# A change to a kernel

A Trainium2 kernel in raw Bass. Each change is traced through the code before it is run; then its result is given, and at the end why.

## The inputs

The reference program's inputs, by name, type and shape:

~~~text
L0_attn_x: float32 [2, 1024, 512]
L0_attn_Wq: float32 [512, 512]
L0_attn_bq: float32 [512]
L0_attn_Wk: float32 [512, 16]
L0_attn_bk: float32 [16]
L0_attn_Wv: float32 [512, 16]
L0_attn_bv: float32 [16]
L0_attn_Wo: float32 [512, 512]
L0_attn_bo: float32 [512]
L0_ffn_w_gate_up: float32 [2752, 512]
L0_ffn_w_down: float32 [512, 1376]
L1_attn_Wq: float32 [512, 512]
L1_attn_Wk: float32 [512, 128]
L1_attn_Wv: float32 [512, 128]
L1_attn_Wo: float32 [512, 512]
L1_ffn_W_base: float32 [512, 512]
L1_ffn_b_base: float32 [512]
L1_ffn_W_router: float32 [8, 512]
L1_ffn_lora_A: float32 [8, 16, 512]
L1_ffn_lora_B: float32 [8, 512, 16]
~~~

## The kernel

This version passes the check below. Parts that the changes do not touch are left out, as marked.

~~~python
from contextlib import ExitStack
import concourse.bass as bass
from concourse import mybir
ALU = mybir.AluOpType
ACT = mybir.ActivationFunctionType
BF16 = mybir.dt.bfloat16
F32 = mybir.dt.float32
F32R = mybir.dt.float32r
U32 = mybir.dt.uint32
AX_X = mybir.AxisListType.X
P = 128
B, N, D = 2, 1024, 512
T = B * N
TT = T // P
KC = D // P
CH = 512
NCH = T // CH
H, DH = 32, 16
HG = 4
NG = H // HG
KT = N // P
QC = N // CH
TPC = CH // P
F = 1376
FT = -(-F // P)
E, R = 8, 16
W_SLOTS = 3
ROUNDS = [list(range(j, min(j + W_SLOTS, FT))) for j in range(0, FT, W_SLOTS)]
# ... lines 29 to 31 left out
SLOTS = 3
GROUPS = B * NG
# ... lines 34 to 40 stand in the diff
M_DMAS = [4, 2]
OFFSET = [0, 1]
MROWS = 2
HALF = P // 2
XN_RING = [8, TT]
NX = TPC * HG
MAX_END = [1.0, 0.95]
LAST_MAX_END = [0.42, 0.0]
AHEAD = [6, NX]
FIRST_PROJ = [7, 2]
STEPS_PER_QUAD = 3
O_BYTES = 128
T_BANKS = (0, 1, 2, 7)
def width_f(j):
    return min(P, F - j * P)
def main_items(causal, qc):
    kts = TPC * (qc + 1) if causal else KT
    return [(kt, h, max(0, kt - TPC * qc) * P if causal else 0) for kt in range(kts) for h in range(HG)]
def weight_views(t, j):
    w = width_f(j)
    gu = KC * 2 * P
# ... lines 62 to 82 stand in the diff
    return tiles[0:6] + norms[2] + tiles[6:9] + norms[3] + tiles[9:TT]
def build(nc, x, wq0, bq0, wk0, bk0, wv0, bv0, wo0, bo0, wgu, wdn, wq1, wk1, wv1, wo1,
          wbase, bbase, wrt, la, lb, rcos, rsin, out):
    ctx = ExitStack()
    with ctx:
# ... lines 88 to 91 left out
        qparts = [nc.dram_tensor(f"qparts{l}", [B * H, PARTS[l] * DH, N], (F32, BF16)[l], kind="Internal").ap() for l in (0, 1)]
        kparts = [nc.dram_tensor(f"kparts{l}", [B * kv, PARTS[l] * DH, N], (F32, BF16)[l], kind="Internal").ap()
                  for l, kv in ((0, 1), (1, NG))]
        acc = sb("acc", [P, TT, D])
        xnT = sb("xnT", [P, KC, T])
# ... lines 97 to 101 left out
        bias_o = sb("bias_o", [P, D])
# ... lines 103 to 106 left out
        sel = sb("sel", [P, 4, P])
# ... lines 108 to 115 left out
        with ExitStack() as own:
            def fb(name, shape, dt=F32):
                return own.enter_context(nc.sbuf_tensor(name, shape, dt))
            GU = KC * 2 * P
            w_hi = fb("w_hi", [P, W_SLOTS, GU + D], F32R)
            w_lo = fb("w_lo", [P, W_SLOTS, GU + D], F32R)
            h_hi = fb("h_hi", [P, 2, CH], F32R)
            h_lo = fb("h_lo", [P, 2, CH], F32R)
            w_raw = fb("w_raw", [P, 2, GU + D])
            x_hi = fb("x_hi", [P, 2, KC, CH], F32R)
            x_lo = fb("x_lo", [P, 2, KC, CH], F32R)
            xn0 = fb("xn0", [P, XN_RING[0], D])
            sil = xn0[:, 0:2, :]
            hid = xn0[:, 2:4, :]
        NQ = KC + 1
        SLOT = HG * N // 2 + N
        PROJECTION = NQ * (2 + PARTS[0]) * CH + 2 * N
        with ExitStack() as own:
            fb("below_slots", [P, PROJECTION])
# ... lines 135 to 151 left out
        def region(cols, dt=F32, parts=P):
            a = used[0]
            used[0] += cols
            assert used[0] <= AR, used[0]
            v = arena[0:parts, a:a + cols]
            return v if dt == F32 else v.bitcast(dt)
        used[0] = XN1
        xn = [[xn0[:, i, :] for i in range(XN_RING[0])], [region(D) for _ in range(XN_RING[1])]]
        res = xn[1][0:8]
        used[0] = 0
        w_base = region(KC * D).rearrange("p (k f) -> p k f", k=KC)
        w_ar = region(KC * (E * R + E)).rearrange("p (k f) -> p k f", k=KC)
        w_lb = region(D)
        hl = region(TT * (E * R + E)).rearrange("p (t f) -> p t f", t=TT)
        hw = region(TT * E * R).rearrange("p (t f) -> p t f", t=TT)
# ... lines 167 to 178 left out
        gate = region(TT * E).rearrange("p (t f) -> p t f", t=TT)
# ... lines 180 to 193 left out
        inv = region(NCH * P).rearrange("p (c q) -> p c q", c=NCH)
# ... lines 195 to 212 left out
        def bank(i, n=1):
            return ps[:, i * CH:(i + n) * CH]
        def sems(l):
            names = (
                     "eps_done sqrt_done xn_ready xn_T xnT_ready acc_biased q_ready q32_ready rope_done hi_done rest_ready mid_done "
                     "lo_done p_masked v_ready v_done v_slot_ready s_ready p_ready pv_done o_copied x_ready "
# ... lines 219 to 225 stand in the diff
            S["q_out"] = [sem(f"q_out{m}_{l}") for m in range(NQ)]
            S["slot_in"] = [sem(f"slot_in{u}_{l}") for u in range(SLOTS)]
            S["m_in"] = [sem(f"m_in{c}_{l}") for c in range(QC)]
            S["o_out"] = [sem(f"o_out{c}_{l}") for c in range(QC)]
            S["raw_in"] = [sem(f"raw_in{i}_{l}") for i in range(2 - 2 * l)]
            S["stored"] = [sem(f"stored{i}_{l}") for i in range(8 * l)]
# ... lines 232 to 236 left out
        x_in = [sem(f"x_in{g}") for g in range(NCH)]
        rope_in = sem("rope_in")
        bias_in = [sem("bias_in0"), sem("bias_in1")]
# ... lines 240 to 245 left out
        KVW = [DH, NG * DH]
        V_STEPS = [NCH, TT]
        per_group = [sum(len(main_items(l == 1, c)) for c in range(QC)) for l in (0, 1)]
        group_quads = [n // HG for n in per_group]
# ... lines 250 to 256 stand in the diff
                sp.dma_start(w_o[:, :, :], (wo0, wo1)[l].rearrange("(k p) n -> p k n", p=P)).then_inc(L[l]["wo_in"], 16)
            def load_projections(l):
# ... lines 259 to 271 left out
            def load_ffn0(js):
                S = L[0]
                for j in js:
                    w = width_f(j)
                    raw = w_raw[:, j % 2, :]
                    gu = raw[:, 0:GU].rearrange("p (k g c) -> p k g c", k=KC, g=2)
                    if j >= 2:
                        sp.wait_ge(S["w_ready"], j - 1)
                    for g in range(2):
                        sp.dma_start(gu[:, :, g, 0:w], wgu[:, g * F + j * P:g * F + j * P + w].rearrange("(k p) n -> p k n", p=P)).then_inc(S["raw_in"][j % 2], 16)
                    sp.dma_start(raw[0:w, GU:GU + D], wdn[j * P:j * P + w, :]).then_inc(S["raw_in"][j % 2], 16)
# ... lines 283 to 357 left out
            def attention(l):
# ... lines 359 to 370 left out
                for n in range(GROUPS):
# ... lines 372 to 376 left out
                    store_o(l, n, 0)
                    if n < GROUPS - 1:
# ... lines 379 to 394 stand in the diff
                    sp.wait_ge(L[0]["o_copied"], GROUPS * QC + 1)
                    load_ffn1()
# ... lines 397 to 407 left out
        def _(pool):
# ... lines 409 to 418 left out
            pool.memset(sel[:, :, :], 0.0).then_inc(sel_made, 1)
            for k in range(KC):
                pool.wait_ge(sel_made, k + 1)
                g = sel[:, :, :].rearrange("p a (g d) -> p a g d", d=DH)
                pool.affine_select(out=g, in_=g, compare_op=ALU.not_equal, fill=1.0, base=-32 * k,
                                   pattern=[[-1, 4], [-4, P // DH], [0, DH]], channel_multiplier=1).then_inc(sel_made, 1)
            pool.iota(iota8u[:, :], pattern=[[1, E]], base=0, channel_multiplier=0).then_inc(iota_done, 1)
            pool.wait_ge(iota_done, 1)
# ... lines 427 to 436 stand in the diff
                        pool.memset(k_slot1[u][ROWS[1]:ROWS[1] + MROWS, :], 1.0).then_inc(S["v_slot_ready"], 1)
                    else:
# ... lines 439 to 441 left out
                pool.wait_ge(S["lo_done"], NCH * NQ)
# ... lines 443 to 446 left out
                def low(c):
                    pool.wait_ge(S["xo_hi_done"], KC * (c + 1))
                    pool.tensor_tensor(xo_lo[:, c % 2, :, :], xnT[:, :, c * CH:(c + 1) * CH], xo_hi[:, c % 2, :, :].bitcast(F32),
                                       ALU.subtract).then_inc(S["xo_ready"], 1)
# ... lines 451 to 456 stand in the diff
                        if (n, c) == (GROUPS - 2, 1):
                            low(0)
# ... lines 459 to 475 left out
        def _(act):
            for l in (0, 1):
                S = L[l]
                def deviation(l, g):
                    act.wait_ge(L[l]["eps_done"], g + 1)
                    act.activation(std[:, g * TPC:(g + 1) * TPC], var[:, g * TPC:(g + 1) * TPC], ACT.Sqrt).then_inc(L[l]["sqrt_done"], 1)
# ... lines 482 to 488 stand in the diff
                        act.wait_ge(S["hl_ready"], t + 1)
                        act.activation(hl[:, t, :], bank(3 + t % 4)[:, 0:E * R + E], ACT.Copy).then_inc(S["hl_sb"], 1)
                if l == 1:
# ... lines 492 to 495 left out
                    copy_T(2)
                    deviation(1, 3)
                    copy_hl(0)
# ... lines 499 to 528 stand in the diff
                    for t in range(TT):
                        act.wait_ge(S["hwT_ready"], t + 1)
                        act.activation(hwT[:, t, :], bank(t % 2)[:, 0:P], ACT.Copy).then_inc(S["hwT_sb"], 1)
                if l == 0:
                    act.wait_ge(S["wp_in"], 16 * 6)
                def high(i, src, bias):
                    c, m = divmod(i, NQ)
                    rows = DH if (m == KC and l == 0) else P
                    if c:
                        act.wait_ge(S["q_out"][m], c * (16 * PARTS[l]))
                    dst = part1[m][0:rows, 0, :] if l else part0[m][0:rows, 0, :]
# ... lines 540 to 547 left out
                for i in range(NCH * NQ):
                    c, m = divmod(i, NQ)
                    rows = 2 * DH if (m == KC and l == 0) else P
# ... lines 551 to 623 left out
        def _(dve):
# ... lines 625 to 630 left out
            def moments(l, g):
                S = L[l]
                ts = range(g * TPC, (g + 1) * TPC)
                q = slice(g * TPC, (g + 1) * TPC)
                for t in ts:
                    chained(dve.bn_stats(stats[:, t, :], acc[:, t, :]))
                wait_chain()
                for t in ts:
                    chained(dve.bn_aggr(mv[:, t, :], stats[:, t, :]))
                wait_chain()
                dve.tensor_scalar(var[:, q], mv[:, q, 1], EPS, None, ALU.add).then_inc(S["eps_done"], 1)
            def normalise(l, g):
                S = L[l]
                ts = range(g * TPC, (g + 1) * TPC)
                q = slice(g * TPC, (g + 1) * TPC)
                dve.wait_ge(S["sqrt_done"], g + 1)
                chained(dve.reciprocal(rstd[:, q], std[:, q]))
                wait_chain()
                chained(dve.tensor_tensor(nwt[:, q], rstd[:, q], rstd[:, q], ALU.mult))
                wait_chain()
                chained(dve.tensor_tensor(std[:, q], nwt[:, q], var[:, q], ALU.mult))
                wait_chain()
                chained(dve.tensor_scalar(nwt[:, q], std[:, q], -0.5, 1.5, ALU.mult, ALU.add))
                wait_chain()
                chained(dve.tensor_tensor(std[:, q], rstd[:, q], nwt[:, q], ALU.mult))
                wait_chain()
                for t in ts:
                    if t >= XN_RING[l]:
# ... lines 659 to 707 stand in the diff
                    for t in range(TT):
                        dve.wait_ge(S["hl_sb"], t + 1)
# ... lines 710 to 712 left out
                    dve.tensor_tensor(gap, top[:, :, 1], top[:, :, 0], ALU.subtract).then_inc(S["gap_done"], 1)
# ... lines 714 to 732 left out
                    for t in range(TT):
                        dve.tensor_scalar(gate1[:, t, :], iota8[:, :], topf[:, t, 0:1], wt1[:, t:t + 1], ALU.is_equal, ALU.mult).then_inc(dve_chain, 1)
                        made[0] += 1
                        dve.tensor_scalar(gate2[:, t, :], iota8[:, :], topf[:, t, 1:2], wt2[:, t:t + 1], ALU.is_equal, ALU.mult).then_inc(dve_chain, 1)
                        made[0] += 1
                    dve.wait_ge(dve_chain, made[0])
                    dve.tensor_tensor(gate, gate1, gate2, ALU.add).then_inc(dve_chain, 1)
                    made[0] += 1
                    dve.wait_ge(dve_chain, made[0])
                    for t in range(TT):
                        g = gate[:, t, :].rearrange("p (e o) -> p e o", o=1).to_broadcast([P, E, R])
# ... lines 744 to 750 stand in the diff
                    dve.wait_ge(rope_in, 32)
                def take_v(c):
                    dve.wait_ge(S["v_ready"], c + 1)
                    src = bank(5 + c % 3)[:, 0:2 * DH * TPC].rearrange("p (t d) -> p t d", t=TPC)
                    k0 = c % QC * TPC
                    dve.tensor_copy(v_all[:, c // QC, k0:k0 + TPC, 0:DH], src[:, :, DH:2 * DH]).then_inc(S["v_done"], 1)
# ... lines 757 to 766 left out
                def lower(i):
                    m = i % NQ
                    rows = DH if m == KC else P
# ... lines 770 to 797 left out
                if l == 0:
                    take_v(NCH - 1)
                def maximum(j, n, c, qt, h):
# ... lines 801 to 808 stand in the diff
                                          AX_X, ALU.max).then_inc(S["x_done"], 1)
# ... lines 810 to 815 left out
                    dve.tensor_scalar(negm[c][0:NX, 0, :], mt, -1.0, None, ALU.mult).then_inc(S["mhi_done"], 1)
# ... lines 817 to 820 left out
                    dve.sem_inc(S["x_done"], 1)
# ... lines 822 to 826 left out
                for n, block_ in enumerate(max_blocks()):
                    if n == GROUPS - 4:
                        invert(0, QC, NG)
                    for item in block_:
                        maximum(done, *item)
                        done += 1
                ring = tail_ring()
# ... lines 834 to 840 stand in the diff
                    dve.wait_ge(S["xo_hi_done"], KC * (c + 1))
                    dve.tensor_tensor(xo_lo[:, c % 2, :, :], xnT[:, :, c * CH:(c + 1) * CH], xo_hi[:, c % 2, :, :].bitcast(F32),
                                      ALU.subtract).then_inc(S["xo_ready"], 1)
# ... lines 844 to 849 stand in the diff
                        else:
                            if t >= 8:
                                dve.wait_ge(S["stored"][t % 8], 16)
                            dve.tensor_tensor(res[t % 8], acc[:, t, :], src, ALU.add).then_inc(S["y2_evac"], 1)
                def chunk_moments(g):
                    if l == 0:
                        dve.wait_ge(S["y2_evac"], (g + 1) * TPC)
# ... lines 857 to 883 left out
        def _(pe):
# ... lines 885 to 889 left out
            for l in (0, 1):
# ... lines 891 to 923 stand in the diff
                            pe.wait_ge(S["w_ready"], j + 1)
                            pe.wait_ge(S["hid_done"], base + max(1, n))
                            for g in range(2):
                                for k in range(KC):
                                    f0 = (2 * k + g) * P
# ... lines 929 to 941 stand in the diff
                            pe.wait_ge(S["xnT_ready"], t + 1)
# ... lines 943 to 946 left out
                            for k in range(KC):
                                last = pe.matmul(bank(3 + t % 4)[:, 0:E * R + E], xnT[:, k, t * P:(t + 1) * P], w_ar[:, k, :],
# ... lines 949 to 969 left out
                    for t in range(TT):
# ... lines 971 to 973 left out
                        pe.transpose(bank(t % 2)[:, 0:P], hw[:, t, :], ident[:, :]).then_inc(S["hwT_ready"], 1)
# ... lines 975 to 977 left out
                            base_product(t + 3)
# ... lines 979 to 985 stand in the diff
                def transpose_v(c):
# ... lines 987 to 989 left out
                    for t in range(TPC):
                        last = pe.transpose(bank(5 + c % 3)[:, 2 * DH * t:2 * DH * (t + 1)], q32[KC][0:2 * DH, t * P:(t + 1) * P],
                                            ident[0:2 * DH, 0:2 * DH])
                    last.then_inc(S["v_ready"], 1)
                for c in range(NCH):
# ... lines 995 to 1000 stand in the diff
                            last = pe.matmul(bank(m)[0:wide, :], w, xnT[:, k, c * CH:(c + 1) * CH],
                                             start=(k == 0), stop=(k == KC - 1))
                        last.then_inc(S["q_ready"], 1)
# ... lines 1004 to 1007 left out
                for t in range(TT if l else 0):
                    if t >= 3:
                        pe.wait_ge(S["v_done"], t - 2)
                    for k in range(KC):
                        last = pe.matmul(bank(5 + t % 3)[:, 0:kw], xnT[:, k, t * P:(t + 1) * P], w_kv[:, k, kw:2 * kw],
                                         start=(k == 0), stop=(k == KC - 1))
                    last.then_inc(S["v_ready"], 1)
                pe.wait_ge(S["v_done"], V_STEPS[l])
                pe.wait_ge(S["q32_ready"], NCH * NQ)
                causal = l == 1
                items = [main_items(causal, c) for c in range(QC)]
# ... lines 1019 to 1029 stand in the diff
                    if r >= 4:
                        kind, c, i = ring[r - 4]
                        if kind == "tile":
                            pe.wait_ge(S["y2_evac"], i + 1)
# ... lines 1034 to 1051 stand in the diff
                        pe.wait_ge(S["xo_ready"], c + 1)
                        pe.wait_ge(S["x_done"], items_in_all)
# ... lines 1054 to 1061 stand in the diff
                def max_piece(j, n, c, qt, h, k0, k1, w):
                    dst = bank(3 + 2 * (j % 2), 2)
# ... lines 1064 to 1070 stand in the diff
                    if qt is None:
                        pe.transpose(dst[0:NX, 0:P], maxes[c], ident[:, :]).then_inc(S["x_ready"], 1)
                        return
                    u = n % SLOTS
                    if causal:
                        last = pe.matmul(dst[:, k0:k1], q_slot1[u][0:ROWS[1], c, h, qt * P:(qt + 1) * P], k_slot1[u][0:ROWS[1], k0:k1],
                                         start=True, stop=k1 < w)
                        if k1 == w:
                            last = pe.matmul(dst[:, w - P:w], identb[:, :], mask_qk[:, :], start=False, stop=True)
                    else:
                        r = row0(h)
                        last = pe.matmul(dst[:, k0:k1], q_slot[u][r:r + ROWS[0], c, h % 2, qt * P:(qt + 1) * P].bitcast(F32R),
                                         k_slot[u][r:r + ROWS[0], k0:k1].bitcast(F32R), start=True, stop=True, tile_position=(r, 0))
                    if k1 == w:
                        last.then_inc(S["x_ready"], 1)
                def pieces(n, lo, hi):
                    r = []
                    for e, item in enumerate(blocks[n]):
                        if lo <= e < hi:
                            w = 1 if item[2] is None else max_width(causal, item[1], item[2])
                            r += [(starts[n] + e,) + item + (k0, min(w, k0 + CH), w) for k0 in range(0, w, CH)]
                    return r
# ... lines 1093 to 1099 stand in the diff
                        before += c if k1 == w else 0
                    return [OFFSET[l] + a * MAX_END[l] * group_items / max(1, before) for a in at]
# ... lines 1102 to 1105 left out
                def attend():
# ... lines 1107 to 1109 left out
                    def pv_quad():
# ... lines 1111 to 1114 left out
                        for idx, _, n, c, kt, h, q0, nkt in quad:
                            if kt == 0 and h == 0:
                                pe.wait_ge(S["o_copied"], n * QC + c + 1)
                            mm = pe.matmul(bank(7)[32 * h:32 * h + DH + 1, q0:CH], v_slot[n % SLOTS][:, kt, :], prob[idx % P_RING][:, q0:CH],
# ... lines 1119 to 1174 left out
def kernel(**inputs):
# ... lines 1176 to 1200 left out
    for name, a in laid.items():
        arrays[f"in_{name}"] = a
        args.append(nc.dram_tensor(f"in_{name}", a.shape, _mybir.dt.from_np(a.dtype), kind="ExternalInput").ap())
    args.append(nc.dram_tensor("out_0", (T, D), F32, kind="ExternalOutput").ap())
# ... lines 1205 to 1207 left out
~~~

## The check

Each version is built for the chip and then run in the instruction-level simulator with its race detector on. The run must end, and the outputs must be finite and agree with the reference within bounds. A version can fail by a data race, a semaphore race, a deadlock, NaN or inf, wrong values, a read of memory that it has not written, or a refusal by the build. The simulator fills memory that was never written with NaN and refuses most reads of bytes that still belong to an earlier tile.

## Change 1, to the kernel above

~~~diff
--- before.py
+++ after.py
@@ -34,7 +34,7 @@
 SP_RING, PQ = 3, 2
 P_RING = PQ * HG
 BURST_AT = 3
-COPY_AT = 5
+COPY_AT = 3
 HI_LAG = 2
 PARTS = [2, 3]
 ROWS = [3 * DH, 6 * DH]
@@ -62,21 +62,27 @@
     return (t[:, 0:gu].rearrange("p (q c) -> p q c", c=P)[:, :, 0:w], t[0:w, gu:gu + D])
 def row0(h):
     return HALF * (h // 2)
+NORMS = [(None, c, None, k) for c in range(QC) for k in (0, 2)]
 def max_blocks():
     heads = (2, 0, 3, 1)
     blocks = []
     for n in range(B * NG):
         r = [[(n, c, qt, h) for qt in range(TPC) for h in heads] for c in range(QC)]
         before = [(n - 1, 1, None, None)] if n else []
-        norms = [(None, c, None, k) for c in range(QC) for k in range(KC)] if n == GROUPS - 2 else []
-        blocks.append(r[0][:2] + before + norms + r[0][2:] + r[1][:2] + [(n, 0, None, None)] + r[1][2:])
+        first = r[0]
+        if n == GROUPS - 2:
+            first = first[:2]
+            for i, norm in enumerate(NORMS):
+                first = first + r[0][2 + 3 * i:5 + 3 * i] + [norm]
+            first = first + r[0][2 + 3 * len(NORMS):]
+        blocks.append(first[:2] + before + first[2:] + r[1][:2] + [(n, 0, None, None)] + r[1][2:])
     blocks[-1].append((B * NG - 1, 1, None, None))
     return blocks
 def max_width(causal, qc, qt):
     return (TPC * qc + qt + 1) * P if causal else N
 def norms_through():
     items = [item for block in max_blocks() for item in block]
-    return items.index((None, QC - 1, None, KC - 1)) + 1
+    return items.index(NORMS[-1]) + 1
 def tail_ring():
     norms = [[("norm", c, k) for k in range(KC)] for c in range(NCH)]
     tiles = [("tile", t // TPC, t) for t in range(TT)]
@@ -219,7 +225,7 @@
                      "x_done mhi_done m_ready inv_ready norm_ready on_ready y2_ready y2_evac wo_hi_done "
                      "wo_ready xo_hi_done xo_ready ").split()
             names += ((
-                     "gu_ready silu_done prod_done hhi_done hid_done whi_done w_ready xhi_done xc_ready y_ready "
+                     "gu_ready silu_done prod_done hhi_done hid_done whi_done w_ready xhi_done xc_ready slot_free y_ready "
                      "y_evac ").split(), (
                      "hl_ready hl_sb gap_done egap_done hw_done hwT_ready hwT_sb b_ready b_evac ").split())[l]
             S = {n: sem(f"{n}_{l}") for n in names}
@@ -250,7 +256,7 @@
         block = ctx.enter_context(nc.Block())
         @block.sync
         def _(sp):
-            for g in range(NCH):
+            def load_x(g):
                 sp.dma_start(acc[:, g * TPC:(g + 1) * TPC, :],
                              x[g * CH:(g + 1) * CH, :].rearrange("(t p) d -> p t d", p=P)).then_inc(x_in[g], 16)
             def load_output_weight(l):
@@ -379,16 +385,20 @@
                         max_rows(l, v, 0, (n + 1) * QC)
                     store_o(l, n, 1)
                     if l == 0 and n == 2:
-                        sp.wait_ge(S["acc_biased"], TT)
-                        sp.dma_start(bias_o[:, :], bbase.partition_broadcast(P)).then_inc(bias_in[1], 16)
                         sp.wait_ge(S["q_ready"], NCH * NQ)
                         load_projections(1)
                     if l == 0 and n == GROUPS - 4:
                         sp.wait_ge(S["wo_ready"], 1)
                         load_output_weight(1)
-            load_ffn0(range(0, 2))
+                        sp.wait_ge(S["acc_biased"], TT)
+                        sp.dma_start(bias_o[:, :], bbase.partition_broadcast(P)).then_inc(bias_in[1], 16)
+            for g in range(NCH):
+                load_x(g)
+                if g < W_SLOTS:
+                    load_ffn0([g])
+            load_ffn0(range(W_SLOTS, W_SLOTS + 2))
             load_projections(0)
-            load_ffn0(range(2, FT))
+            load_ffn0(range(W_SLOTS + 2, FT))
             for l in (0, 1):
                 S = L[l]
                 if l == 1:
@@ -427,10 +437,6 @@
             pool.tensor_copy(iota8[:, :], iota8u[:, :]).then_inc(iota_done, 1)
             for l in (0, 1):
                 S = L[l]
-                pool.wait_ge(bias_in[l], 16)
-                for t in range(TT):
-                    pool.wait_ge(S["xn_ready"], t + 1)
-                    pool.tensor_tensor(acc[:, t, :], acc[:, t, :], bias_o[:, :], ALU.add).then_inc(S["acc_biased"], 1)
                 pool.wait_ge(S["lo_done"], NQ)
                 for u in range(SLOTS):
                     if l:
@@ -451,6 +457,12 @@
                 at = 0
                 for n in range(GROUPS):
                     for c in range(QC):
+                        if c == 1 and 1 <= n <= TT // 2:
+                            if n == 1:
+                                pool.wait_ge(bias_in[l], 16)
+                                pool.wait_ge(S["b_evac"] if l else S["y_evac"], TT if l else TT * len(ROUNDS) + 1)
+                            for t in (2 * n - 2, 2 * n - 1):
+                                pool.tensor_tensor(acc[:, t, :], acc[:, t, :], bias_o[:, :], ALU.add).then_inc(S["acc_biased"], 1)
                         if (n, c) == (GROUPS - 5, 0):
                             pool.wait_ge(S["wo_hi_done"], KC)
                             pool.tensor_tensor(wo_lo[:, :, :], w_o[:, :, :], wo_hi[:, :, :].bitcast(F32), ALU.subtract).then_inc(S["wo_ready"], 1)
@@ -482,7 +494,7 @@
                 def copy_T(g):
                     for t in range(g * TPC, (g + 1) * TPC):
                         act.wait_ge(S["xn_T"], t + 1)
-                        src = bank(T_BANKS[t % 4] if l else t % 2)
+                        src = bank(T_BANKS[t % 4] if l else 4 + t % 4)
                         act.activation(xnT[:, :, t * P:(t + 1) * P], src.rearrange("p (k q) -> p k q", k=KC), ACT.Copy).then_inc(S["xnT_ready"], 1)
                 def copy_hl(g):
                     for t in range(g * TPC, (g + 1) * TPC):
@@ -499,30 +511,48 @@
                     copy_T(3)
                     for g in range(1, NCH):
                         copy_hl(g)
-                else:
-                    for g in range(NCH):
-                        deviation(0, g)
-                        copy_T(g)
                 if l == 0:
-                    def x_high(p, tokens):
-                        act.activation(x_hi[:, p, :, :], xnT[:, :, tokens], ACT.Copy).then_inc(S["xhi_done"], 1)
-                    x_high(0, slice(0, CH))
+                    def x_high(c):
+                        act.wait_ge(S["xnT_ready"], min(TT, (c + 1) * TPC))
+                        act.activation(x_hi[:, c % 2, :, :], xnT[:, :, c % NCH * CH:(c % NCH + 1) * CH], ACT.Copy).then_inc(S["xhi_done"], 1)
+                    def w_high(j):
+                        r, n = divmod(j, W_SLOTS)
+                        act.wait_ge(S["raw_in"][j % 2], 48 * (j // 2 + 1))
+                        if r and n < W_SLOTS - 1:
+                            act.wait_ge(S["slot_free"], (W_SLOTS - 1) * NCH * (r - 1) + (W_SLOTS - 1) * (NCH - 1) + n + 1)
+                        elif r:
+                            act.wait_ge(S["y_ready"], TT * r)
+                        for raw, hi in zip(weight_views(w_raw[:, j % 2, :], j), weight_views(w_hi[:, n, :], j)):
+                            act.activation(hi, raw, ACT.Copy).then_inc(S["whi_done"], 1)
+                    def gate(r, c, n):
+                        j = ROUNDS[r][n]
+                        w = width_f(j)
+                        act.wait_ge(S["gu_ready"], NCH * W_SLOTS * r + c * len(ROUNDS[r]) + n + 1)
+                        act.activation(sil[0:w, n % 2, :], bank(n % 2)[0:w, :], ACT.Silu).then_inc(S["silu_done"], 1)
+                    deviation(0, 0)
+                    w_high(0)
+                    copy_T(0)
+                    x_high(0)
+                    w_high(1)
+                    deviation(0, 1)
+                    w_high(2)
                     for r, js in enumerate(ROUNDS):
-                        for n, j in enumerate(js):
-                            act.wait_ge(S["raw_in"][j % 2], 48 * (j // 2 + 1))
-                            if r:
-                                act.wait_ge(S["y_ready"], TT * r)
-                            for raw, hi in zip(weight_views(w_raw[:, j % 2, :], j), weight_views(w_hi[:, n, :], j)):
-                                act.activation(hi, raw, ACT.Copy).then_inc(S["whi_done"], 1)
-                        with act.Fori(0, NCH // 2) as i:
-                            for half in range(2):
-                                base = NCH * W_SLOTS * r + (2 * i + half) * len(js)
-                                for n, j in enumerate(js):
-                                    w = width_f(j)
-                                    act.wait_ge(S["gu_ready"], base + n + 1)
-                                    act.activation(sil[0:w, n % 2, :], bank(n % 2)[0:w, :], ACT.Silu).then_inc(S["silu_done"], 1)
-                                    if n == 0:
-                                        x_high(1 - half, bass.ds(i * CH * 2 + CH, CH) if half == 0 else bass.ds(i * (-CH * 2) + CH * 2, CH))
+                        for c in range(NCH):
+                            after = c == NCH - 1 and r < len(ROUNDS) - 1
+                            gate(r, c, 0)
+                            if r == 0 and c < NCH - 1:
+                                copy_T(c + 1)
+                            x_high(c + 1)
+                            gate(r, c, 1)
+                            if r == 0 and c < 2:
+                                deviation(0, c + 2)
+                            if after:
+                                w_high(ROUNDS[r + 1][0])
+                            if len(js) > 2:
+                                gate(r, c, 2)
+                            if after:
+                                for j in ROUNDS[r + 1][1:]:
+                                    w_high(j)
                 else:
                     act.wait_ge(S["gap_done"], 1)
                     act.activation(egap, gap, ACT.Exp).then_inc(S["egap_done"], 1)
@@ -659,49 +689,67 @@
                         dve.wait_ge(S["xn_T"], t - XN_RING[l] + 1)
                     dve.tensor_scalar(xn[l][t % XN_RING[l]], acc[:, t, :], mv[:, t, 0:1], std[:, t:t + 1], ALU.subtract,
                                       ALU.mult).then_inc(S["xn_ready"], 1)
-            for g in range(NCH):
-                dve.wait_ge(x_in[g], 16)
-                moments(0, g)
-                normalise(0, g)
             for l in (0, 1):
                 S = L[l]
                 if l == 0:
-                    def x_low(p, tokens, n):
-                        dve.wait_ge(S["xhi_done"], n)
-                        dve.tensor_tensor(x_lo[:, p, :, :], xnT[:, :, tokens], x_hi[:, p, :, :].bitcast(F32),
+                    def x_low(i):
+                        c = i % NCH
+                        dve.wait_ge(S["xhi_done"], i + 1)
+                        dve.tensor_tensor(x_lo[:, c % 2, :, :], xnT[:, :, c * CH:(c + 1) * CH], x_hi[:, c % 2, :, :].bitcast(F32),
                                           ALU.subtract).then_inc(S["xc_ready"], 1)
-                    dve.wait_ge(S["xnT_ready"], TT)
-                    x_low(0, slice(0, CH), 1)
+                    def w_low(j):
+                        n = j % W_SLOTS
+                        dve.wait_ge(S["whi_done"], 2 * (j + 1))
+                        last = None
+                        for raw, hi, lo in zip(weight_views(w_raw[:, j % 2, :], j), weight_views(w_hi[:, n, :], j),
+                                               weight_views(w_lo[:, n, :], j)):
+                            last = dve.tensor_tensor(lo, raw, hi.bitcast(F32), ALU.subtract)
+                        last.then_inc(S["w_ready"], 1)
+                    def hidden(r, c, n):
+                        w = width_f(ROUNDS[r][n])
+                        i = NCH * W_SLOTS * r + c * len(ROUNDS[r]) + n + 1
+                        dve.wait_ge(S["silu_done"], i)
+                        dve.tensor_tensor(hid[0:w, n % 2, :], sil[0:w, n % 2, :], bank(2 + n % 2)[0:w, :], ALU.mult).then_inc(S["prod_done"], 1)
+                        dve.wait_ge(S["prod_done"], i)
+                        dve.tensor_copy(h_hi[0:w, n % 2, :], hid[0:w, n % 2, :]).then_inc(S["hhi_done"], 1)
+                        dve.wait_ge(S["hhi_done"], i)
+                        dve.tensor_tensor(h_lo[0:w, n % 2, :], hid[0:w, n % 2, :], h_hi[0:w, n % 2, :].bitcast(F32),
+                                          ALU.subtract).then_inc(S["hid_done"], 1)
+                    def first_moments(g):
+                        dve.wait_ge(x_in[g], 16)
+                        moments(0, g)
+                    first_moments(0)
+                    normalise(0, 0)
+                    w_low(0)
+                    first_moments(1)
+                    dve.wait_ge(S["xnT_ready"], TPC)
+                    x_low(0)
+                    w_low(1)
+                    normalise(0, 1)
+                    w_low(2)
                     for r, js in enumerate(ROUNDS):
-                        for n, j in enumerate(js):
-                            dve.wait_ge(S["whi_done"], 2 * (j + 1))
-                            last = None
-                            for raw, hi, lo in zip(weight_views(w_raw[:, j % 2, :], j), weight_views(w_hi[:, n, :], j),
-                                                   weight_views(w_lo[:, n, :], j)):
-                                last = dve.tensor_tensor(lo, raw, hi.bitcast(F32), ALU.subtract)
-                            last.then_inc(S["w_ready"], 1)
-                        with dve.Fori(0, NCH // 2) as i:
-                            for half in range(2):
-                                chunk = 2 * i + half
-                                base = NCH * W_SLOTS * r + chunk * len(js)
-                                for n, j in enumerate(js):
-                                    w = width_f(j)
-                                    dve.wait_ge(S["silu_done"], base + n + 1)
-                                    dve.tensor_tensor(hid[0:w, n % 2, :], sil[0:w, n % 2, :], bank(2 + n % 2)[0:w, :], ALU.mult).then_inc(S["prod_done"], 1)
-                                    dve.wait_ge(S["prod_done"], base + n + 1)
-                                    dve.tensor_copy(h_hi[0:w, n % 2, :], hid[0:w, n % 2, :]).then_inc(S["hhi_done"], 1)
-                                    dve.wait_ge(S["hhi_done"], base + n + 1)
-                                    dve.tensor_tensor(h_lo[0:w, n % 2, :], hid[0:w, n % 2, :], h_hi[0:w, n % 2, :].bitcast(F32),
-                                                      ALU.subtract).then_inc(S["hid_done"], 1)
-                                    if n == 0:
-                                        x_low(1 - half, bass.ds(i * CH * 2 + CH, CH) if half == 0 else bass.ds(i * (-CH * 2) + CH * 2, CH),
-                                              NCH * r + chunk + 2)
-                                for t in range(TPC):
-                                    tile = chunk * TPC + t
-                                    dve.wait_ge(S["acc_biased"], tile + 1)
-                                    dve.wait_ge(S["y_ready"], TT * r + tile + 1)
-                                    a = acc[:, bass.ds(tile, 1), :].rearrange("p o d -> p (o d)")
-                                    dve.tensor_tensor(a, a, bank(4 + t), ALU.add).then_inc(S["y_evac"], 1)
+                        for c in range(NCH):
+                            after = c == NCH - 1 and r < len(ROUNDS) - 1
+                            hidden(r, c, 0)
+                            hidden(r, c, 1)
+                            if r == 0 and c < 2:
+                                first_moments(c + 2)
+                            if r < len(ROUNDS) - 1 or c < NCH - 1:
+                                x_low(NCH * r + c + 1)
+                            if after:
+                                w_low(ROUNDS[r + 1][0])
+                            if len(js) > 2:
+                                hidden(r, c, 2)
+                            if after:
+                                w_low(ROUNDS[r + 1][1])
+                            for t in range(c * TPC, (c + 1) * TPC):
+                                dve.wait_ge(S["y_ready"], TT * r + t + 1)
+                                dve.tensor_tensor(acc[:, t, :], acc[:, t, :], bank(4 + t % TPC), ALU.add).then_inc(S["y_evac"], 1)
+                            if r == 0 and c < 2:
+                                normalise(0, c + 2)
+                            if after:
+                                for j in ROUNDS[r + 1][2:]:
+                                    w_low(j)
                 else:
                     dve.wait_ge(iota_done, 2)
                     lg = hl[:, :, E * R:E * R + E]
@@ -744,7 +792,6 @@
                         dve.tensor_tensor(hw[:, t, :].rearrange("p (e r) -> p e r", e=E),
                                           hl[:, t, 0:E * R].rearrange("p (e r) -> p e r", e=E), g, ALU.mult).then_inc(S["hw_done"], 1)
                     for t in range(TT):
-                        dve.wait_ge(S["acc_biased"], t + 1)
                         dve.wait_ge(S["b_ready"], t + 1)
                         dve.tensor_tensor(acc[:, t, :], acc[:, t, :], bank(2 + t % 6), ALU.add).then_inc(S["b_evac"], 1)
                 if l:
@@ -801,8 +848,8 @@
                     src = bank(3 + 2 * (j % 2), 2)
                     dve.wait_ge(S["x_ready"], j + 1)
                     if n is None:
-                        o = xnT[:, h, c * CH:(c + 1) * CH]
-                        dve.tensor_tensor(o, o, src[:, 0:CH], ALU.mult).then_inc(S["x_done"], 1)
+                        o = xnT[:, h:h + 2, c * CH:(c + 1) * CH]
+                        dve.tensor_tensor(o, o, src.rearrange("p (k q) -> p k q", k=2), ALU.mult).then_inc(S["x_done"], 1)
                         return
                     if qt is not None:
                         dve.tensor_reduce(maxes[c][:, h * TPC + qt:h * TPC + qt + 1], src[:, 0:max_width(l == 1, c, qt)],
@@ -834,7 +881,7 @@
                 def norm(c):
                     for k in range(KC):
                         r = ring.index(("norm", c, k))
-                        dve.wait_ge(S["norm_ready"], (c - QC) * KC + k + 1)
+                        dve.wait_ge(S["norm_ready"], c - QC + 1)
                         o = xnT[:, k, c * CH:(c + 1) * CH]
                         dve.tensor_tensor(o, o, bank(3 + r % 4), ALU.mult).then_inc(S["on_ready"], 1)
                 def low(c):
@@ -844,6 +891,7 @@
                 def evac(t0, t1):
                     for t in range(t0, t1):
                         src = bank(3 + ring.index(("tile", t // TPC, t)) % 4)
+                        dve.wait_ge(S["acc_biased"], t + 1)
                         dve.wait_ge(S["y2_ready"], t + 1)
                         if l == 0:
                             dve.tensor_tensor(acc[:, t, :], acc[:, t, :], src, ALU.add).then_inc(S["y2_evac"], 1)
@@ -891,33 +939,34 @@
                 S = L[l]
                 def transpose_x(t):
                     pe.wait_ge(S["xn_ready"], t + 1)
-                    lag = 4 if l else 2
-                    if t >= lag:
-                        pe.wait_ge(S["xnT_ready"], t - lag + 1)
-                    dst = bank(T_BANKS[t % 4] if l else t % 2)
+                    if t >= 4:
+                        pe.wait_ge(S["xnT_ready"], t - 3)
+                    dst = bank(T_BANKS[t % 4] if l else 4 + t % 4)
                     for k in range(KC):
                         last = pe.transpose(dst[:, k * P:(k + 1) * P], xn[l][t % XN_RING[l]][:, k * P:(k + 1) * P], ident[:, :])
                     last.then_inc(S["xn_T"], 1)
                 if l == 0:
-                    for t in range(TT):
+                    for t in range(TPC):
                         transpose_x(t)
-                    pe.wait_ge(S["xnT_ready"], TT)
-                if l == 0:
                     pe.sem_inc(S["hid_done"], 1)
                     pe.sem_inc(S["y_evac"], 1)
-                    def chunk_of_round(r, js, c, p):
+                    def chunk_of_round(r, js, c):
+                        p = c % 2
                         base = NCH * W_SLOTS * r + c * len(js)
                         def down(n):
                             w = width_f(js[n])
                             pe.wait_ge(S["hid_done"], base + n + 2)
                             if n == 0:
                                 pe.wait_ge(S["y_evac"], TT * r + c * TPC + 1)
+                                pe.wait_ge(S["xnT_ready"], min(TT, (c + 2) * TPC))
                             for t in range(TPC):
                                 q = slice(t * P, (t + 1) * P)
                                 last = passes(bank(4 + t), h_hi[0:w, n % 2, q], h_lo[0:w, n % 2, q], w_hi[0:w, n, GU:GU + D],
                                               w_lo[0:w, n, GU:GU + D], n == 0, n == len(js) - 1)
                                 if n == len(js) - 1:
                                     last.then_inc(S["y_ready"], 1)
+                            if n < len(js) - 1:
+                                last.then_inc(S["slot_free"], 1)
                         pe.wait_ge(S["xc_ready"], NCH * r + c + 1)
                         for n, j in enumerate(js):
                             w = width_f(j)
@@ -929,13 +978,16 @@
                                     last = passes(bank(2 * g + n % 2)[0:w, :], w_hi[:, n, f0:f0 + w], w_lo[:, n, f0:f0 + w],
                                                   x_hi[:, p, k, :], x_lo[:, p, k, :], k == 0, k == KC - 1)
                             last.then_inc(S["gu_ready"], 1)
+                            if n == 0 and r == 0 and c < NCH - 1:
+                                pe.wait_ge(S["y_evac"], c * TPC + 1)
+                                for t in range((c + 1) * TPC, (c + 2) * TPC):
+                                    transpose_x(t)
                             if n >= 1:
                                 down(n - 1)
                         down(len(js) - 1)
                     for r, js in enumerate(ROUNDS):
-                        with pe.Fori(0, NCH // 2) as i:
-                            for half in range(2):
-                                chunk_of_round(r, js, 2 * i + half, half)
+                        for c in range(NCH):
+                            chunk_of_round(r, js, c)
                 else:
                     def lora_in(g):
                         for t in range(g * TPC, (g + 1) * TPC):
@@ -979,7 +1031,7 @@
                     lora_product(TT - 1)
                 pe.wait_ge(S["wp_in"], 16 * (6 if l == 0 else 3))
                 if l == 0:
-                    pe.wait_ge(S["y_evac"], TT * len(ROUNDS) + 1)
+                    pe.wait_ge(S["hid_done"], NCH * FT + 1)
                 else:
                     pe.wait_ge(S["b_evac"], TT)
                 kw = KVW[l]
@@ -995,6 +1047,8 @@
                     for m in range(NQ):
                         if c:
                             pe.wait_ge(S["q32_ready"], (c - 1) * NQ + m + 1)
+                        elif l == 0 and m == KC:
+                            pe.wait_ge(S["y_evac"], TT * len(ROUNDS) + 1)
                         for k in range(KC):
                             wide = P if m < KC or l else 2 * kw
                             w = w_q[:, k, m * P:(m + 1) * P] if m < KC else w_kv[:, k, 0:wide]
@@ -1019,11 +1073,12 @@
                 group_items = per_group[l]
                 pe.sem_inc(S["o_copied"], 1)
                 pe.sem_inc(S["pv_done"], PQ)
-                def broadcast(dst, c, k):
-                    rows = slice(32 * k, 32 * (k + 1))
+                def broadcast(dsts, c, k0):
                     for a in range(TPC):
-                        mm = pe.matmul(dst[:, a * P:(a + 1) * P], sel[rows, a, :], inv[rows, c, :], start=True, stop=True,
-                                       tile_position=(32 * k, 0))
+                        for k, dst in enumerate(dsts, k0):
+                            rows = slice(32 * k, 32 * (k + 1))
+                            mm = pe.matmul(dst[:, a * P:(a + 1) * P], sel[rows, a, :], inv[rows, c, :], start=True, stop=True,
+                                           tile_position=(32 * k, 0))
                     return mm
                 ring = tail_ring()
                 def ring_free(r):
@@ -1034,18 +1089,22 @@
                         else:
                             pe.wait_ge(S["on_ready"], (c - QC) * KC + i + 1)
                 def tail_step(step):
-                    r, k = 0, step
-                    while k >= (KC if ring[r][0] == "tile" else 1):
-                        k -= KC if ring[r][0] == "tile" else 1
-                        r += 1
+                    r, k = divmod(step, KC)
+                    if r >= 6:
+                        r += KC - 1
+                    if r >= 6 + KC + 3:
+                        r += KC - 1
                     kind, c, i = ring[r]
                     dst = bank(3 + r % 4)
+                    if kind == "norm":
+                        if k == 0:
+                            for j in range(KC):
+                                ring_free(r + j)
+                            pe.wait_ge(S["inv_ready"], c)
+                            broadcast([bank(3 + (r + j) % 4) for j in range(KC)], c, 0).then_inc(S["norm_ready"], 1)
+                        return
                     if k == 0:
                         ring_free(r)
-                    if kind == "norm":
-                        pe.wait_ge(S["inv_ready"], c)
-                        broadcast(dst, c, i).then_inc(S["norm_ready"], 1)
-                        return
                     q = slice(i % TPC * P, (i % TPC + 1) * P)
                     if k == 0:
                         pe.wait_ge(S["wo_ready"], 1)
@@ -1054,8 +1113,8 @@
                     last = passes(dst, xo_hi[:, c % 2, k, q], xo_lo[:, c % 2, k, q], wo_hi[:, k, :], wo_lo[:, k, :], k == 0, k == KC - 1)
                     if k == KC - 1:
                         last.then_inc(S["y2_ready"], 1)
-                steps_in_all = sum(KC if kind == "tile" else 1 for kind, c, i in ring)
-                before_end = 6 * KC + KC
+                steps_in_all = (TT + 2) * KC
+                before_end = 6 * KC + 1
                 blocks = max_blocks()
                 items_in_all = sum(len(b) for b in blocks)
                 starts = [sum(len(b) for b in blocks[:n]) for n in range(GROUPS)]
@@ -1064,7 +1123,7 @@
                     if n is None:
                         pe.wait_ge(S["inv_ready"], 1)
                         pe.wait_ge(S["x_done"], j - 1)
-                        broadcast(dst[:, 0:CH], c, h).then_inc(S["x_ready"], 1)
+                        broadcast([dst[:, 0:CH], dst[:, CH:2 * CH]], c, h).then_inc(S["x_ready"], 1)
                         return
                     if k0 == 0 and j >= 2:
                         pe.wait_ge(S["x_done"], j if (n, c, qt) == (GROUPS - 1, 1, None) else j - 1)
@@ -1093,7 +1152,7 @@
                 def cut(n):
                     return blocks[n].index((n, 0, None, None)) + AHEAD[l] - 1
                 def pace(todo):
-                    cost = [500 if item[1] is None else 0 if item[3] is None else w + 100 for *item, k0, k1, w in todo]
+                    cost = [900 if item[1] is None else 0 if item[3] is None else w + 100 for *item, k0, k1, w in todo]
                     at, before = [], 0
                     for (*item, k0, k1, w), c in zip(todo, cost):
                         at.append(before + (0 if causal else c * k0 // w))
~~~

### Trace

1. The hunks in order.
- `COPY_AT` goes from 5 to 3 (a placement constant).
- `NORMS` holds 4 items with k in (0, 2), spread through block GROUPS-2. `norms_through` indexes the last one.
- Semaphore `slot_free` is added for layer 0.
- SP: `load_x(g)` is interleaved with `load_ffn0([g])`. The `bias_o` reload moves from n == 2 to n == GROUPS - 4.
- Pool: the bias add moves into attention, n from 1 to 8.
- ACT: layer 0 transposes use banks 4 to 7. `deviation`, `copy_T`, `x_high`, `w_high` and `gate` are unrolled and interleaved.
- DVE: `first_moments`, `normalise`, `x_low`, `w_low` and `hidden` are interleaved. The `acc_biased` wait moves to `evac`. The norm product covers two banks.
- PE: only 4 transposes come first; the rest sit inside round 0. `slot_free` is incremented. `y_evac` is awaited later. `broadcast` takes several banks. The tail steps and the pace cost change.

2. Constants: TT = 16, TPC = 4, NCH = 4, GROUPS = 16, FT = 11, and ROUNDS has lengths 3, 3, 3, 2.

Blocks: `r[0]` has 16 items. Four norms take slices 2:5, 5:8, 8:11 and 11:14, then 14: remains. Nothing is lost. A norm item uses row tiles k and k+1 on two different banks, so within one item the PSUM page's warning about row tiles sharing a bank is not touched.

3. SP loading. `load_ffn0([2])` waits `w_ready` >= 1, which `w_low(0)` gives. That needs `whi_done` 2 from `w_high(0)`, which needs `raw_in[0]` 48, already queued. `load_x(3)` follows it. j = 3 needs 2, j = 4 needs 3, j = 5 needs 4. `load_projections(0)` is mostly left out. No cycle shows here.

4. Start of layer 0. DVE does moments 0, normalise 0 (`sqrt_done` 1), `w_low(0)`, moments 1, waits `xnT_ready` 4, then `x_low(0)`, `w_low(1)`, normalise 1, `w_low(2)`. ACT does deviation 0, `w_high(0)`, `copy_T(0)`, `x_high(0)`, `w_high(1)`, deviation 1 (`eps_done` 2, given by moments 1), `w_high(2)`. PE transposes tiles 0 to 3 and waits `xc_ready` 1. All of this proceeds.

5. Weight slots. For r = 1, `w_high(3)` waits slot_free 0 + 6 + 0 + 1 = 7 and `w_high(4)` waits 8. Chunk 3 of round 0 gives 7 at `down(0)` and 8 at `down(1)`. For r = 3 the values are 23 and 24, and three full rounds give 24. Slot 2 waits `y_ready` 16r. `w_low` follows through `whi_done`. The weight slots are therefore protected on both halves.

6. PSUM banks 4 to 7. Transposes of chunk c+1 wait `y_evac` c*4+1, so earlier y tiles are out. `down(0)` waits `xnT_ready` min(16, (c+2)*4), so the copies are out before y starts. At c = 3 that is 16. After the FFN, banks 0 to 3 are guarded by `hid_done` 4*11+1 = 45, exactly the total. Bank 4 is guarded by `y_evac` 65 at m == KC. No bank conflict appears.

7. x_hi and x_lo. `x_high(c+1)` follows `gate(r, c, 0)`, whose gu matmuls come after those of chunk c-1 on PE, where MATMULs complete in order. The slot is free. `x_low(i)` waits `xhi_done` i+1, with counts 1 to 16; ACT makes a 17th that nothing reads.

8. What else did the old order protect? The printed, unchanged lines are `sil = xn0[:, 0:2, :]`, `hid = xn0[:, 2:4, :]` and `xn = [[xn0[:, i, :] for i in range(XN_RING[0])], ...]` with XN_RING[0] = 8. So sil 0 and 1 are xn slots 0 and 1, and hid 0 and 1 are xn slots 2 and 3. Formerly all 16 tiles were transposed, with `pe.wait_ge(S["xnT_ready"], TT)`, before any gate matmul. Now normalising overlaps the gates.

- Tiles 0 to 3 in slots 0 to 3: their transposes precede the first gu matmul on PE, and `gate(0,0,0)` waits `gu_ready` 1. Safe.
- Tiles 4 to 7 in slots 4 to 7: sil and hid do not reach them. Safe.
- Tiles 8 to 11, group 2: slots t % 8 = 0 to 3. These are exactly the sil and hid bytes.

9. Group 2 followed. DVE runs `normalise(0, 2)` at the end of r = 0, c = 0, after the four y evacuations. Tile 8 waits `xn_T` 1 and tile 11 waits `xn_T` 4, both long met. It then writes xn0[:, 0] to xn0[:, 3].

PE chunk 1, n = 0 waits `xc_ready` 2 (`x_low(1)`, earlier on DVE), `w_ready` 1 and `hid_done` base + 1 = 4 (`hidden(0,0,2)`, earlier on DVE). None of these waits on normalise 2 or on the y evacuations of chunk 0. It posts `gu_ready` 4.

ACT `gate(0, 1, 0)` waits only `gu_ready` 0 + 3 + 0 + 1 = 4 and then writes `sil[0:w, 0, :]` = xn0[:, 0, :]. Tile 8 is written to the same bytes by DVE. Nothing orders the ACT write against the DVE write.

10. The reader. After gu n = 0 of chunk 1, PE waits `y_evac` 5 and runs `transpose_x(8)`, which waits `xn_ready` 9 and reads xn0[:, 0, :]. The ACT silu needs no `xn_T`, so it races this read as well. On DVE, `hidden(0, 1, 0)` writes hid 0 = xn0[:, 2], tile 10's slot, after `silu_done` 4 only. It is queued behind normalise 2, but PE's `transpose_x(10)` is not ordered before it.

Could `copy_T(2)` close it? It stands after `gate(0, 1, 0)` on ACT, so it comes too late. Could `acc` or stats waits? They touch no xn slot. The overlap stays open, and depending on timing the silu value or the normalised tile is lost.

11. Group 3 takes slots 4 to 7, so chunk 2 is clean. The fault is confined to chunk 1, and it occurs in every run.

12. Bias adds. Pool at (1, 1) waits `y_evac` 65 or `b_evac` 16, and covers tiles 0 to 15 by n = 8. DVE `evac` waits `acc_biased` t+1. SP reloads `bias_o` at n = 12 after 16. Pool in layer 1 waits `bias_in[1]`. This part is ordered.

13. Tail: 16 tiles plus 2 norm groups give 18*4 steps. r = 6 maps to the first norm, and the next quotient becomes 10. Three tiles run to 12, then the second norm is at 13. `norm_ready` is one per chunk and DVE waits c - 1 for c = 2, 3. The counts match.

14. Weighing. No wait cycle or build refusal was found. The unordered accesses to xn0 slots 0 and 2 between ACT, DVE and PE hold on any schedule, because no semaphore chain joins them, and they would be met in round 0 before any output exists. Wrong values could follow, but the race detector should report first. The forecast is a data race.

Verdict before the run: it fails with a data race (chance of passing: 5 in 100).

### Result

The version failed with a data race.

~~~text
RaceCondition: Single-core race (core 0)
WRITE(xn0) without proper synchronization with prior op READ(xn0) which is PE instruction #165, but this WRITE is only synchronized with PE instructions through #164.
Prior Instruction I-11844 :  PE Matmult wait:S[xnT_ready_0]>=5 out=[dt.float32@ps_set+2048:[[4096, 128], [1, 128]]] in=[dt.float32@ident_set:[[128, 128], [1, 128]], dt.float32@xn0_set:[[4096, 128], [1, 128]]] start_tensor_calc=True stop_tensor_calc=True is_transpose=True tile_size=(128, 128) tile_position=(0, 0) 
Current Instruction I-2988 : ACT Activation wait:S[gu_ready_0]>=4 out=[dt.float32@xn0_set:[[4096, 128], [1, 512]]] in=[dt.float32@ps_set:[[4096, 128], [1, 512]], 0, 1, 0] func=ActivationFunctionType.Silu  update:S[silu_done_0]++1
~~~

## Trying a fix

Steps 8 to 10 found this. PE #165, waiting `xnT_ready_0>=5`, is `transpose_x(8)` reading slot 0; the Silu waiting `gu_ready_0>=4` is `gate(0, 1, 0)`. Late tiles need slots outside `sil` and `hid`. Against step 13, `tail_step` maps its norm groups to 9 and 16; also mended.

~~~diff
--- before.py
+++ after.py
@@ -61,4 +61,6 @@
     gu = KC * 2 * P
     return (t[:, 0:gu].rearrange("p (q c) -> p q c", c=P)[:, :, 0:w], t[0:w, gu:gu + D])
+def xn_slot(l, t):
+    return t if l or t < TPC else TPC + t % TPC
 def row0(h):
     return HALF * (h // 2)
@@ -687,6 +689,6 @@
                 for t in ts:
                     if t >= XN_RING[l]:
-                        dve.wait_ge(S["xn_T"], t - XN_RING[l] + 1)
-                    dve.tensor_scalar(xn[l][t % XN_RING[l]], acc[:, t, :], mv[:, t, 0:1], std[:, t:t + 1], ALU.subtract,
+                        dve.wait_ge(S["xn_T"], t - TPC + 1)
+                    dve.tensor_scalar(xn[l][xn_slot(l, t)], acc[:, t, :], mv[:, t, 0:1], std[:, t:t + 1], ALU.subtract,
                                       ALU.mult).then_inc(S["xn_ready"], 1)
             for l in (0, 1):
@@ -944,5 +946,5 @@
                     dst = bank(T_BANKS[t % 4] if l else 4 + t % 4)
                     for k in range(KC):
-                        last = pe.transpose(dst[:, k * P:(k + 1) * P], xn[l][t % XN_RING[l]][:, k * P:(k + 1) * P], ident[:, :])
+                        last = pe.transpose(dst[:, k * P:(k + 1) * P], xn[l][xn_slot(l, t)][:, k * P:(k + 1) * P], ident[:, :])
                     last.then_inc(S["xn_T"], 1)
                 if l == 0:
@@ -1091,7 +1093,7 @@
                 def tail_step(step):
                     r, k = divmod(step, KC)
-                    if r >= 6:
+                    if r > 6:
                         r += KC - 1
-                    if r >= 6 + KC + 3:
+                    if r > 6 + KC + 3:
                         r += KC - 1
                     kind, c, i = ring[r]
~~~

Tiles 4 to 15 now rotate through slots 4 to 7. Tile 8 waits `xn_T` 5, given in chunk 0 before its y tiles, so no cycle arises. In the tail, r = 9 made `ring_free(10)` await `on_ready` 1, which needs the `norm_ready` behind it: a deadlock. The strict comparisons give 6 and 13, matching DVE's banks. Left-out placement code and memory reused after the feed-forward part remain the risks. Chance of passing: 77 in 100.

The patched version passed the check.

The run confirms that with late tiles in slots 4 to 7 and the strict comparisons the whole kernel runs clean (not run on a chip). The slot hunks cure the reported race, because slots 4 to 7 lie outside `sil` and `hid`. By the printed lines the tail hunk removes the wait cycle. Given up is reuse of slots 0 to 3, so tile 8 waits for tile 4's transpose instead of tile 0's. The overlap of phases stays. No run tested the tail hunk alone.

## Why change 1 failed

The deciding rule comes from the message: a write needs a semaphore chain from an earlier read of the same bytes on another engine. Before the change, all 16 calls of `transpose_x` stood ahead of every gate-up matmul on PE, so ACT's wait on `gu_ready` covered their reads too. The Trainium skill's architecture overview calls unsynchronised concurrent access a real hazard, so a chip could transpose silu values as tile 8 (not run).

The tail slip, which no run showed, falls under another rule: a step must not wait for an increment that only its own result can bring about.

The trace in hindsight. The forecast was right. Step 8 found the alias and step 10 the reported pair; step 9's DVE write against the ACT write is also unordered, though the message does not name it.

Step 13 is false where it says "r = 6 maps to the first norm" and puts the second norm "at 13": `if r >= 6: r += KC - 1` turns quotient 6 into 9, and quotient 10 ends at 16. By the printed lines the first of these is a hang (not run), so step 14's "No wait cycle" is false too. The result leaves this open, since the race stops the run in round 0. In the patched version quotient 6 gives 6 and quotient 10 gives 13; that hunk has no part in the reported race.

Step 3 left `load_projections(0)` to unprinted lines.

To carry over. When a change overlaps two phases that ran one after the other, list every view that shares a buffer across them, here `sil`, `hid` and `xn[0]` in `xn0`, and find what orders each pair, a semaphore wait or one engine's program order that a later wait covers. When an index map over grouped steps is rewritten, evaluate it at the first step of each group.
